# A change to a kernel

A Trainium2 kernel in raw Bass. Each change is traced through the code before it is run; then its result is given, and at the end why.

## The inputs

From the reference program:

~~~python
kernel_name = 'mk_decoder_preln_d1_seqx_r4_2c1977'
~~~

The reference program's inputs, by name, type and shape:

~~~text
x: float32 [4, 1024, 256]
ctx_1024: float32 [4, 64, 256]
mask_Bx1x1xS2_ik0: int32 [4, 1, 1, 64]
mask_1x1xSxS2_ik0: int32 [1, 1, 1024, 64]
L0_attn_q_proj_w: float32 [256, 256]
L0_attn_k_proj_w: float32 [256, 256]
L0_attn_v_proj_w: float32 [256, 256]
L0_attn_b_proj_w: float32 [4, 256]
L0_attn_q_conv_w: float32 [256, 4]
L0_attn_k_conv_w: float32 [256, 4]
L0_attn_v_conv_w: float32 [256, 4]
L0_attn_fir_short_w: float32 [4, 64, 3]
L0_attn_fir_long_w: float32 [4, 64, 31]
L0_attn_fg_w1: float32 [256, 448]
L0_attn_fg_b1: float32 [256]
L0_attn_fg_w2: float32 [4, 256]
L0_attn_fg_b2: float32 [4]
L0_attn_logit_temp: float32 [1]
L0_attn_o_norm_w: float32 [64]
L0_attn_o_proj_w: float32 [256, 256]
L0_xattn_Wq: float32 [256, 256]
L0_xattn_bq: float32 [256]
L0_xattn_Wk: float32 [256, 256]
L0_xattn_bk: float32 [256]
L0_xattn_Wv: float32 [256, 256]
L0_xattn_bv: float32 [256]
L0_ffn_gate_w: float32 [8, 256]
L0_ffn_lb_bias: float32 [8]
L0_ffn_expert_gate_w: float32 [8, 128, 256]
L0_ffn_expert_up_w: float32 [8, 128, 256]
L0_ffn_expert_down_w: float32 [8, 256, 128]
L0_ffn_shared_gate_w: float32 [256, 256]
L0_ffn_shared_up_w: float32 [256, 256]
L0_ffn_shared_down_w: float32 [256, 256]
~~~

## The kernel

This version passes the check below. Parts that the changes do not touch are left out, as marked.

~~~python
from contextlib import ExitStack
from itertools import cycle
import numpy as np
import concourse.bass as bass
from concourse import mybir
ALU = mybir.AluOpType
ACT = mybir.ActivationFunctionType
AX = mybir.AxisListType
F32 = mybir.dt.float32
BF16 = mybir.dt.bfloat16
I32 = mybir.dt.int32
P = 128
B, L, D = 4, 1024, 256
G = 2
GT = L // G
T = GT // P
NG = B * G
H, DH = 4, 64
HT = T * H
CK = D // P
CONV, FS, FL = 4, 3, 31
XH, XD, S2 = 16, 16, 64
NPAIR = XH // 2
E, EI = 8, 128
ES = 10
NEG = -1.0e9
MIN_LOCAL = 0.05
LEVELS = (1, 2, 4, 8, 16, 32, 64)
QB = 32
NQ = P // QB
HALF = QB // 2
NBLK = L // QB
# ... lines 33 to 45 stand in the diff
SLOTS = 256 * P
AHEAD = 6
ROW = D + 2
YS = 8
assert E * max(REGION) + E - 1 <= 256
def columns(spec):
    at, out = 0, {}
    for name, width in spec:
        out[name] = (at, at + width)
        at += width
    return out, at
CONST, NCONST = columns([("ident", P), ("lower", P), ("upper", P)] + [(f"level{s}", P) for s in LEVELS]
                        + [("eye64", DH), ("headsel", 2), ("mean_s", P), ("mean_l", P), ("ones", P),
                           ("head16", 8), ("eye32", 32), ("before", E * E), ("past", 32)])
PARAM, NPARAM = columns([("conv", 6 * CONV), ("fir_s", CK * FS), ("fir_l", CK * FL), ("fg_b1", CK),
                         ("bq", CK), ("bk", CK), ("bv", D), ("fg_b2", 4), ("lb", E), ("temp", 1), ("onorm", 1)])
WEIGHT, NWEIGHT = columns([("k", CK * D), ("q", CK * D), ("v", CK * D), ("beta", CK * H), ("fg1", 4 * D),
                           ("fg2", CK * 4), ("o", CK * D), ("route", CK * E), ("xq", CK * D), ("xk", CK * D),
                           ("xv", CK * D)])
PER_GROUP = {
    "hs_stats_ready": 1, "hs_rstd_ready": 1, "hs_rows_ready": 1, "hs_stored": 16, "halo_ready": 1,
    "first_tap": 6, "conv_ready": 6, "act_ready": 6, "squares_ready": 4, "rnorm_ready": 1,
    "v_stored": 16, "v_spread": 2,
    "v_loaded": 16, "hs_loaded": 16, "long_loaded": 16,
    "gram_ready": 16, "diag_ready": 16, "units_ready": 1, "solved": 1, "diag_cleared": 4, "rows_ready": 8,
    "compact_ready": 1, "blocks_ready": 1, "short_done": 2, "delta_ready": 4, "exp_ready": 1, "gate_ready": 2,
    "mix_ready": 2, "osq_ready": 2, "oms_ready": 2, "orms_ready": 2, "on_ready": 1,
    "x_stats_ready": 2, "x_rstd_ready": 2, "x_rows_ready": 2, "mask_ready": 1, "top_ready": 8, "x2_ready": 1,
    "rows_added": 1, "scores_ready": 1, "prefix_ready": 1, "slots_ready": 1,
}
PER_BATCH = {"ctx_loaded": 48, "kblk_ready": 1, "kq0_stored": 16, "kq1_stored": 16, "kq0_loaded": 16,
             "kq1_loaded": 16, "long0_stored": 16, "long1_stored": 16, "long2_stored": 16, "long3_stored": 16}
def decoder(nc, x, ctxT, pad_row, pad_col, sub, subT, const_d, param_d, weight_d, ffn_d, out, x2_d, xnT_d):
    es = ExitStack()
    with es:
        def sb(name, shape, dt=F32):
            return es.enter_context(nc.sbuf_tensor(name, shape, dt))
        sems = {}
        def sem(name):
            if name not in sems:
                sems[name] = es.enter_context(nc.semaphore(name))
            return sems[name]
        banks = [es.enter_context(nc.psum_tensor(f"bank{i}", [P, 512], F32)) for i in range(8)]
        bank_filled = [sem(f"bank{i}_filled") for i in range(8)]
        bank_drained = [sem(f"bank{i}_drained") for i in range(8)]
        hs_d = nc.dram_tensor("hs_T", (NG, P, CK, GT), F32, kind="Internal").ap()
        kq_d = nc.dram_tensor("kq_T", (NG, P, 2, 2, GT), F32, kind="Internal").ap()
        v_d = nc.dram_tensor("v_T", (B, P, CK, FS - 1 + L), F32, kind="Internal").ap()
        long_d = nc.dram_tensor("long_T", (NG, P, CK, GT), F32, kind="Internal").ap()
        taps_d = nc.dram_tensor("taps", (CK, P, 2, EXT), F32, kind="Internal").ap()
        slots_x = [nc.dram_tensor(f"slots_x{h}", (SLOTS, ROW), F32, kind="Internal").ap() for h in range(PARTS)]
        results = nc.dram_tensor("results", (2 * NG * GT + TILE0[PARTS] * P, D), F32, kind="Internal").ap()
        LV0, LV1 = CONST["level1"][0], CONST[f"level{LEVELS[-1]}"][1]
        const = sb("const", [P, NCONST - (LV1 - LV0)])
        param = sb("param", [P, NPARAM])
        wt = sb("wt", [P, NWEIGHT])
        def cst_at(n):
            return CONST[n][0] - (LV1 - LV0 if CONST[n][0] >= LV1 else 0)
        def cst(n, rows=slice(0, P)):
            return const[rows, cst_at(n):cst_at(n) + CONST[n][1] - CONST[n][0]]
        def prm(n, i=0, w=None):
            a = PARAM[n][0] + i
            return param[:, a:(a + w) if w else PARAM[n][1]]
        def wgt(n, c, width):
            a = WEIGHT[n][0] + c * width
            return wt[:, a:a + width]
        ident_b = sb("ident_b", [P, P], BF16)
        ones_b = sb("ones_b", [P, P], BF16)
        minus_half = sb("minus_half", [P, 32])
        eps = sb("eps", [P, 2, 8])
        rtemp = sb("rtemp", [P, 8])
        zeros = sb("zeros", [P, CK, FS - 1])
        spare = sb("spare", [P, 1])
        pad_row_ = sb("rows_of_no_token", [P, ROW])
        start32 = sb("start32", [P, HALF, QB])
        xt = sb("xt", [P, G, T, D])
        stats, mv, rstd = ([sb(f"{n}_{i}", [P, T] + w) for i in ("hs", "x")]
                           for n, w in (("stats", [6]), ("mv", [2]), ("rstd", [])))
        st = sb("st", [P, NG, T, 12])
        rn = sb("rn", [P, NG, T, 8])
# ... lines 126 to 223 left out
        tile_e = take(TILE0[PARTS])
        spill = take(TILE0[PARTS])
# ... lines 226 to 271 left out
        S = wt[:, T * 2 * P:T * 2 * P + 4 * P].rearrange("p (s i c) -> p s i c", s=2, i=2)
        assert T * 2 * P + 4 * P <= WEIGHT["beta"][0]
        def window(M, at, width=P):
# ... lines 275 to 334 left out
        def _(pe):
# ... lines 336 to 737 left out
            def tile_experts(h):
                pe.wait_ge(sem("tiles_ready"), h + 1)
                for k in range((NTILE[h] + 7) // 8):
                    w_ = pe.value_load(words[h][0:1, NWORD3 + k:NWORD3 + k + 1], min_val=0, max_val=8 ** 8 - 1)
                    for j in range(8):
                        if 8 * k + j < NTILE[h]:
                            tile_w[TILE0[h] + 8 * k + j] = (w_ >> (3 * j)) & 7
# ... lines 745 to 765 left out
            def tile_step(n):
                if n + 1 == TILE0[1]:
                    tile_experts(1)
                if n + 2 < TILE0[2]:
                    rows_turned(n + 2)
                if 0 <= n + 1 < TILE0[2]:
                    gate_and_up(n + 1)
                if 0 <= n < TILE0[2]:
# ... lines 774 to 810 left out
            steps(TILE0[2] + 1 - at_step[0])
        @block.scalar
        def _(act):
# ... lines 814 to 1022 left out
            def tile_experts(h):
                act.wait_ge(sem("tiles_ready"), h + 1)
                for k in range((NTILE[h] + 7) // 8):
                    w_ = act.value_load(words[h][0:1, NWORD3 + k:NWORD3 + k + 1], min_val=0, max_val=8 ** 8 - 1)
                    for j in range(8):
                        if 8 * k + j < NTILE[h]:
                            tile_w[TILE0[h] + 8 * k + j] = (w_ >> (3 * j)) & 7
# ... lines 1030 to 1035 left out
            def tile_step(n):
                if n + 2 == TILE0[1]:
                    tile_experts(1)
                if n + 2 < TILE0[2]:
                    rows_turned(n + 2)
                    weights(n + 2)
                if 0 <= n + 1 < TILE0[2]:
# ... lines 1043 to 1063 left out
            steps(TILE0[2] + 1 - at_step[0])
        @block.gpsimd
        def _(pool):
# ... lines 1067 to 1113 left out
            def tile_tables():
# ... lines 1115 to 1124 left out
                numbers(spill, [[P, TILE0[PARTS]]], base=2 * NG * GT, channel=1)
# ... lines 1126 to 1137 left out
                        pool.indirect_dma_start(
                            slots_x[PART[i]][:, :],
                            bass.IndirectOffsetOnAxis(ap=slot_at[:, i * T + t, k:k + 1], axis=0),
                            xn_f[:, t, :], None).then_inc(sem(f"scattered{PART[i]}"), 16)
            def pads(h, between=None):
                pool.wait_ge(sem("tiles_ready"), h + 1)
                for e in range(E):
                    if between:
                        between(1)
                    pool.indirect_dma_start(
                        slots_x[h][:, :], bass.IndirectOffsetOnAxis(ap=pad_at[h][:, e:e + 1], axis=0),
                        pad_row_[:, :], None).then_inc(sem(f"padded{h}"), 16)
            def front_rows(i):
                pool.wait_ge(sem("scales_ready"), 2 if i else 1)
                if i:
                    for t in range(T):
                        drained(pool, f"solve{t}{NQ - 1}.{i - 1}")
                kvi = kvt[i % 2]
                for t in range(T):
                    drained(pool, f"kv{t}.{i}")
                    hh = slice(t * H, (t + 1) * H)
                    done(pool.tensor_tensor(Y[:, hh, 0:64], kvi[:, t, 256:512].rearrange("p (h c) -> p h c", h=H),
                                            rb[:, i, t, :].unsqueeze(2).broadcast_to([P, H, DH]), ALU.mult),
                         "rows_ready")
                    done(pool.tensor_tensor(Y[:, hh, 64:128], kvi[:, t, 0:256].rearrange("p (h c) -> p h c", h=H),
                                            sc[:, i, t, :].unsqueeze(2).broadcast_to([P, H, DH]), ALU.mult),
                         "rows_ready")
            def front_solve(i):
                if i:
                    pool.wait_ge(sem("compact_ready"), i)
                if i == 0:
                    pool.wait_ge(start_loaded, 16 * N_START)
                own.link(pool.tensor_copy(rows32, start32[:, :, :]))
                if i >= 2:
                    pool.wait_ge(sem("rows_ready"), 8 * i + 8)
                elif i:
                    pool.wait_ge(sem("tables_made"), N_TABLES_MADE)
                if i:
                    pool.wait_ge(sem("blocks_ready"), i)
                for t in range(T):
                    hh = slice(t * H, (t + 1) * H)
                    pool.wait_ge(sem("gram_ready"), HT * i + H * (t + 1))
                    for r in range(NQ):
                        rr = slice(QB * r, QB * r + QB)
                        done(pool.tensor_copy(diag[rr, :, hh], A[rr, hh, rr].rearrange("p h j -> p j h")),
                             "diag_ready")
                        pool.wait_ge(sem("diag_ready"), HT * i + H * t + r + 1)
            def front_cleared(i):
                for r in range(NQ):
                    rr = slice(QB * r, QB * r + QB)
                    done(pool.memset(A[rr, :, rr], 0.0), "diag_cleared")
                    pool.wait_ge(sem("diag_cleared"), 4 * i + r + 1)
            def front_steps(i, x=None):
                pool.wait_ge(sem("units_ready"), i + 1)
                for k in range(QB - 1, 0, -1):
                    m0 = k // 2
                    nm = HALF - m0
                    tmp = rank1[:, 0:nm * k].rearrange("p (m j) -> p m j", m=nm)
                    own.link(pool.tensor_tensor(tmp, rows32[:, m0:, k].unsqueeze(2).broadcast_to([P, nm, k]),
                                                units[:, 0:k, k].unsqueeze(1).broadcast_to([P, nm, k]), ALU.mult))
                    ins = pool.tensor_tensor(rows32[:, m0:, 0:k], rows32[:, m0:, 0:k], tmp, ALU.subtract)
                    if k > 1:
                        own.link(ins)
                    else:
                        done(ins, "solved")
                    if k == 20 and x is not None:
                        norm_scale(1, "x", 2 * x + 2)
            def body(i, x, ahead):
                if x is not None:
                    norm_scale(1, "x", 2 * x + 1)
                if i >= 2:
                    scatter(i - 2)
                if i == FIRST[1] + 1:
                    pads(0)
                if i == 0:
                    front_solve(1)
                    front_steps(1)
                    front_rows(1)
                elif ahead:
                    front_rows(i + 1)
                    if i >= 2:
                        h = PART[i - 2]
                        pool.wait_ge(sem(f"scattered{h}"), 32 * T * (i - 1 - FIRST[h]))
                    front_solve(i + 1)
                    front_steps(i + 1, x)
                elif x is not None:
                    norm_scale(1, "x", 2 * x + 2)
                for k in range(2):
                    pool.wait_ge(sem("oms_ready"), 2 * i + k + 1)
                    hh = slice(k * HT // 2, (k + 1) * HT // 2)
                    done(pool.tensor_tensor(orn[:, hh], oss[:, hh], minus_half[:, hh], ALU.pow), "orms_ready")
                if ahead:
                    front_cleared(i + 1)
            front_solve(0)
            pool.sem_inc(sem("first_rows_set"), 1)
            front_cleared(0)
            rnorm(NG - 1)
            front_rows(0)
            pool.wait_ge(sem("long_ready"), NG)
            pool.memset(Tf, 0.0).then_inc(setup_main, 1)
            pool.wait_ge(sem("long_ready"), CK * NG)
            tile_tables()
            for i in range(NG):
                body(i, i - 1 if i else None, i + 1 < NG)
            placed_ = [0]
            def place(k_):
                for _ in range(k_):
                    n = placed_[0]
                    placed_[0] += 1
                    drained(pool, f"y.{n}")
                    pool.wait_ge(sem("dest_ready"), n + 1)
                    pool.indirect_dma_start(
                        results[:, :], bass.IndirectOffsetOnAxis(ap=dest[:, n % YS:n % YS + 1], axis=0),
                        ys[:, n % YS, :], None).then_inc(sem(f"ys{n % YS}_stored"), 16)
            norm_scale(1, "x", 2 * NG - 1)
            scatter(NG - 2)
            place(20)
            norm_scale(1, "x", 2 * NG)
            place(6)
            scatter(NG - 1)
            pads(PARTS - 1, place)
            place(TILE0[PARTS] - placed_[0])
        @block.vector
        def _(dve):
            V = dve
            dve.wait_ge(tables_loaded, 16 * N_TABLES)
            n_setup = [0]
            def once(ins):
                n_setup[0] += 1
                ins.then_inc(setup_dve, 1)
                dve.wait_ge(setup_dve, n_setup[0])
            once(V.scalar_tensor_tensor(rtemp[:, 0:1], prm("temp"), -1.0, prm("temp"), ALU.mult, ALU.max))
            own = Steps(dve, "dve_step")
            step, after, link = own.step, own.after, own.link
            dve.wait_ge(setup_pool, N_POOL_SETUP)
            def norm_stats(i, rows, tag):
                for t in range(T):
                    last = step(V.bn_stats(stats[i][:, t, :], rows[:, t, :]))
                after(last)
                V.memset(spare[:, :], 0.0)
                for t in range(T):
                    last = V.bn_aggr(mv[i][:, t, :], stats[i][:, t, :])
                done(last, f"{tag}_stats_ready")
            def norm_rows(i, dst, rows, tag, k):
                dve.wait_ge(sem(f"{tag}_rstd_ready"), k)
                for t in range(T):
                    last = V.tensor_scalar(dst[:, t, :], rows[:, t, :], mv[i][:, t, 0:1], rstd[i][:, t:t + 1],
                                           ALU.subtract, ALU.mult)
                done(last, f"{tag}_rows_ready")
            def hidden_stats(i):
                dve.wait_ge(sem(f"x{i % G}_loaded"), 16 * (i // G + 1))
                norm_stats(0, xt[:, i % G, :, :], "hs")
            def hidden_rows(i):
                if i:
                    drained(dve, f"hsT0.{i - 1}")
                    drained(dve, f"hsT1.{i - 1}")
                norm_rows(0, xn_hs, xt[:, i % G, :, :], "hs", i + 1)
            def halo(i):
                if i % G:
                    done(V.tensor_copy(pre[:, :, 0:CONV - 1], pre[:, :, GT:GT + CONV - 1]), "halo_ready")
                else:
                    done(V.memset(pre[:, :, 0:CONV - 1], 0.0), "halo_ready")
            def conv(i, j):
                k = 6 * i + j
                dve.wait_ge(sem("first_tap"), k + 1)
                at = PARAM["conv"][0] + j * CONV
# ... lines 1304 to 1388 left out
                dve.wait_ge(sem("diag_ready"), HT * (i + 1))
# ... lines 1390 to 1413 left out
            def cross(i):
# ... lines 1415 to 1488 left out
                def rows3():
                    if i:
                        h = PART[i - 1]
                        dve.wait_ge(sem(f"scattered{h}"), 32 * T * (i - FIRST[h]))
# ... lines 1493 to 1516 left out
            def ranks(i):
# ... lines 1518 to 1525 left out
                link(V.tensor_tensor(flat, flat, cst("before").unsqueeze(1).broadcast_to([P, T, E * E]), ALU.mult))
# ... lines 1527 to 1529 left out
                if i != FIRST[PART[i]]:
# ... lines 1531 to 1539 left out
            def slots(i):
# ... lines 1541 to 1544 left out
                if i + 1 == FIRST[PART[i] + 1]:
# ... lines 1546 to 1560 left out
            def tiles(h, pause=lambda: None):
# ... lines 1562 to 1568 left out
                link(V.tensor_tensor(earlier, cst("before").rearrange("p (e f) -> p e f", e=E),
                                     n_tiles.unsqueeze(1).broadcast_to([P, E, E]), ALU.mult))
# ... lines 1571 to 1578 left out
                step(V.tensor_copy(tile_e[:, TILE0[h]:TILE0[h + 1]], tile_of[:, 0, 0:NTILE[h]]))
# ... lines 1580 to 1594 left out
            def body(i, x, ahead):
# ... lines 1596 to 1666 left out
                if i == FIRST[1] + 1:
# ... lines 1668 to 1797 left out
            def tile_step(n):
                if 0 <= n + 1 < TILE0[2]:
                    product(n + 1)
                if 0 <= n < TILE0[2]:
                    result(n)
                if n in PIECES:
# ... lines 1804 to 1885 left out
            steps(TILE0[2] + 1 - at_step[0])
            combines(NG * T - combined[0])
        @block.sync
        def _(sp):
# ... lines 1890 to 1966 left out
            for n in ("kq0_stored", "kq1_stored") + tuple(f"long{k}_stored" for k in range(4)):
# ... lines 1968 to 2030 left out
            def tile_rows(h):
                sp.wait_ge(sem("tiles_ready"), h + 1)
                for k in range((NTILE[h] + 2) // 3):
                    w_ = sp.value_load(words[h][0:1, k:k + 1], min_val=0, max_val=256 ** 3 - 1)
                    for j in range(3):
                        tile_at[TILE0[h] + 3 * k + j] = (w_ >> (8 * j)) & 255
            def load_tile(n):
# ... lines 2038 to 2040 left out
                sp.dma_start(xin[:, n % 8, :], slots_x[n >= TILE0[1]][bass.ds(tile_at[n] * P, P), :])\
                    .then_inc(sem(f"xin{n % 8}_loaded"), 16)
            fetched = [0]
            def fetch(k_):
                for _ in range(k_):
# ... lines 2046 to 2049 left out
                    if j == FIRST[h] * T:
                        for k in range(YS):
                            sp.wait_ge(sem(f"ys{k}_stored"), 16 * len(range(k, TILE0[h + 1], YS)))
# ... lines 2053 to 2070 left out
            for n in range(TILE0[2]):
                if n + AHEAD == TILE0[1]:
                    part_ready(1)
                if n + AHEAD < TILE0[2]:
                    load_tile(n + AHEAD)
                if n == TILE0[1] + 5:
                    fetch(2 * T)
                while 2 * T <= fetched[0] < FIRST[1] * T and PIECES[fetched[0] - 2 * T] + 4 < n:
                    fetch(1)
                if T * stored + T - 1 < len(PIECES) and PIECES[T * stored + T - 1] + 4 < n:
# ... lines 2081 to 2169 left out
~~~

## The check

Each version is built for the chip and then run in the instruction-level simulator with its race detector on. The run must end, and the outputs must be finite and agree with the reference within bounds. A version can fail by a data race, a semaphore race, a deadlock, NaN or inf, wrong values, a read of memory that it has not written, or a refusal by the build. The simulator fills memory that was never written with NaN and refuses most reads of bytes that still belong to an earlier tile.

## Change 1, to the kernel above

~~~diff
--- before.py
+++ after.py
@@ -33,13 +33,13 @@
 GB = GT // QB
 EXT = 2 * QB
 PARTS = 2
-FIRST = (0, 6, NG)
+FIRST = (0, 5, NG)
 LEN = tuple(FIRST[h + 1] - FIRST[h] for h in range(PARTS))
 PART = tuple(h for h in range(PARTS) for _ in range(LEN[h]))
 REGION = tuple(LEN[h] * T + 1 for h in range(PARTS))
 NTILE = tuple(LEN[h] * T * 2 + E - 1 for h in range(PARTS))
 TILE0 = (0, NTILE[0], NTILE[0] + NTILE[1])
-PIECES = tuple(s for s in range(TILE0[1] + 6, TILE0[2] + 1))
+PIECES = tuple(s for s in range(TILE0[1] + 6, TILE0[2] + 1))[:FIRST[1] * T]
 NWORD3 = (max(NTILE) + 2) // 3
 NWORD8 = (3 * NWORD3 + 7) // 8
 NLEVEL = T * max(LEN)
~~~

### Trace

1. The diff has two hunks of meaning.
 - `FIRST = (0, 5, NG)` moves group 5 to part 1. It touches LEN, PART, REGION, NTILE, TILE0, NWORD3, NWORD8, NLEVEL, `slots_x[PART[i]]`, `scattered{h}`, `padded{h}`, and the body where `pads(0)` and the Vector twin run.
 - `PIECES` is cut to `FIRST[1] * T` entries. It touches the combine steps, the fetches and the stores.

2. Numbers: T = 4, NG = 8.
 - Before: LEN (6,2), REGION (25,9), NTILE (55,23), TILE0 (0,55,78), NWORD3 19, NWORD8 8.
 - After: LEN (5,3), REGION (21,13), NTILE (47,31), TILE0 (0,47,78), NWORD3 16, NWORD8 6.
 - The assert gives 8*21+7 = 175 <= 256. The total of 78 tiles, hence `results` and `spill`, is unchanged. The maxima shrink, so no space sum is needed.

3. Do the packed words still cover the tiles? SP reads (47+2)//3 = 16 words for part 0 and 11 for part 1, both within NWORD3. PE and Activation read 6 and 4 words from NWORD3 on; 16+6 = 22 holds them. The surplus `tile_at[47]` from part 0 is replaced by part 1's k = 0 when `part_ready(1)` reloads, if it calls `tile_rows(1)`. Part 1 now assigns `tile_at[79]`, where the passing code reached 78, already past the last tile. The container's declaration is left out. No load uses index 78 or 79.

4. Scatter counts. One `scatter(i)` issues 2*T = 8 DMAs, so 128. At Pool `body(6)`: h = PART[4] = 0, wait 32*4*5 = 640, which is scatters 0 to 4 exactly. At `body(5)`: PART[3], 512. Vector `rows3` for i = 6: h = PART[5] = 1, 32*4*1 = 128, met by `scatter(5)`. For i = 7: 256, met by `scatter(6)`. Each wait equals all increments issued by then, as the Trainium skill's DMA page requires for landed data. This closes.

5. `pads(0)` now runs in `body(6)`, after `scatter(4)`, the last of part 0. Its first line waits `tiles_ready` >= 1. Could this deadlock? Formerly it ran in `body(7)` with `ahead` false; now `front_rows(7)`, `front_solve(7)` and `front_steps(7, 5)` follow it. If Vector waits for `solved` or `diag_ready` of group 7 before `tiles(0)`, both engines stop. Vector's own condition `if i == FIRST[1] + 1:` moves with it to body 6, and slots of group 4 must exist before `scatter(4)` there. The Vector lines before that condition are left out. The passing order already puts `tiles(0)` ahead of the Vector waits for `orms_ready` of the same body and imposes nothing on the group-ahead work. This stays open, with no printed line showing the cycle.

6. Part 1's tables. Pool does `place(20)`, `place(6)`, `scatter(7)`, then `pads(1, place)`, which waits `tiles_ready` >= 2 with 26 tiles placed. With YS = 8, Vector can be at most near tile 34 when it issues `tiles(1)`, since the passing version gets through there. PE needs it at n = 46, Activation at n = 45, SP at n = 41. SP has loaded through tile 46 by then, so 34 steps are fed. No cycle.

7. Ring counts. 47 % 8 = 7 and 55 % 8 = 7. For k = 7 the fetch wait is 16*5 (tiles 7 to 39); tile 47 is the next user of that slot. For k = 0: 16*6 (0 to 40). These cover all of part 0. Later increments only raise the values, after the earlier ones of that slot if result reuse waits on the store; that line is left out and its period is unchanged.

8. PIECES: range(53, 79) has 26 entries, cut to 53..72, 20 pieces. Without the cut, piece 20 would fall in part 1, whose fetch waits for all 78 tiles' stores. The cut closes that. SP at n = 52 fetches 8 after loading tile 58; the first combine is at step 53. At n = 58, `PIECES[0] + 4 = 57 < 58` fetches j = 8 for step 61. The last, fetched = 19, uses PIECES[11] = 64 at n = 69, needed at step 72. Index stays below 20.

9. Stores: `T * stored + T - 1 < 20` allows five groups; the last has PIECES[19] + 4 = 76 < 77, so it goes at n = 77. Its combine is at step 72. Vector then finishes 32-20 = 12 pieces with `combines(NG * T - combined[0])`. SP's tail starts with fetched 20 as before, but stored 5 rather than 3; the tail lines are left out, though both counts are variables.

10. Weighing: every printed scatter, word and ring count follows FIRST, and the PIECES cut removes the one wait that a larger list would create. The riskiest new access is Pool's `pads(0)` in body 6 before `front_rows(7)`, covered by Vector's matching condition `if i == FIRST[1] + 1:` so far as is printed. A deadlock there is the chief remaining danger, then a scratch overlap in `tiles(0)`. The forecast is that the version passes.

Verdict before the run: it passes the check (chance of passing: 66 in 100).

### Result

The version failed with a data race.

~~~text
RaceCondition: Serialization hazard (Pool instruction with Q7 core 2 reading SBUF partitions 32-47 then Pool instruction with Q7 core 0 reading SBUF partitions 32-47): the earlier instruction completes at semaphore $195 >= 128 and engine Pool has only waited for $195 >= 0 when the current instruction issues; two Q7 cores both reading, or both writing, the same 16 SBUF partitions at the same time can corrupt data and hang the Pool engine (seen on trn2 hardware). Make the Pool engine wait for the earlier instruction's completion before it issues the current one.
Earlier instruction:
I-11860 :  PL DMACopy out=[dt.float32@slots_x0_set:[[258, 32768], [1, 258]]] in=[dt.float32@rows_of_no_token_set:[[258, 128], [1, 258]], dt.int32@arena_set+33238:[[33800, 128], [1, 1]], R[Pool_last_index_11858]] queue=qPoolDynamic mode=Copy oob_is_err=True cce_op=AluOpType.bypass single_packet=False ant_dge_precooked=False  update:S[padded0]+=16
Current instruction:
I-11887 :  PL TensorCopy wait:S[diag_ready]>=113 out=[dt.float32@arena_set+1100032:[[33800, 32], [16, 32], [1, 4]]] in=[dt.float32@arena_set+1089824:[[33800, 32], [1, 32], [128, 4]]]  update:S[diag_ready]++1
~~~

## Trying a fix

The message sets the eighth DMA of `pads(0)`, which brings `padded0` to 8 * 16 = 128, against a Pool `tensor_copy` into `diag`. Its wait, `diag_ready` >= 113 = 16 * 7 + 1, places it in `front_solve(7)`, t = 0, r = 1: it starts at partition 32, so core 0 reads partitions 32-47, while core 2 reads them for the full-height DMA. `FIRST[1] = 5` moves `pads(0)` from `body(7)`, where no group work is ahead, to `body(6)`, before `front_solve(7)`. The existing wait there covers `scattered0` only. This repair makes Pool wait for all eight pad DMAs before the first quadrant copy. Beside the `scattered` wait, `front_rows(7)`, which starts at partition 0, can still run first. `pads(1)` has no quadrant work after it.

~~~diff
--- before.py
+++ after.py
@@ -1219,4 +1219,6 @@
                         h = PART[i - 2]
                         pool.wait_ge(sem(f"scattered{h}"), 32 * T * (i - 1 - FIRST[h]))
+                    if i == FIRST[1] + 1:
+                        pool.wait_ge(sem("padded0"), 16 * E)
                     front_solve(i + 1)
                     front_steps(i + 1, x)
~~~

In `body(6)` the wait for 128 counts every increment of `padded0`, so all eight DMAs are complete before the quadrant copies and the later `front_cleared(7)`. The DMAs are already issued and need nothing further from Pool, so no cycle arises, and no space is added. The remaining risk is a second fault hidden by the first: an overlap of `tiles(0)` scratch with the work of body 6, or a combine in left-out lines. Neither shows in the printed lines, so a pass is likelier. Chance of passing: 80 in 100.

The patched version passed the check.

The pass confirms that the added wait removes the reported hazard and that no second fault shows in this check; the patched version was not run on a chip. The patch cures the fault with a real ordering in one body. It gives up the overlap of the eight pad DMAs with `front_solve(7)` and what follows it on Pool, while `front_rows(7)` may still overlap them. The wait is needed only before the copy with `r` = 1, the first that starts at a nonzero partition; the copy with `r` = 0 starts at partition 0, as the DMA does. No other printed place needs the same wait.

## Why change 1 failed

The rule comes from the message: Pool must have waited for an instruction's completion before it issues another where two different Q7 cores would both read, or both write, the same 16 partitions. In the passing kernel `pads(0)` ran in the last body, with `ahead` false, so no `front_solve` or `front_cleared` came after it. Two cores on the same 16 partitions is a real trn2 hazard; whether this pair overlaps in time was not run.

The trace in hindsight. Step 5 went wrong. It saw that `front_rows(7)`, `front_solve(7)` and `front_steps(7, 5)` now follow `pads(0)`, but asked only whether a deadlock could arise, never whether two instructions on Pool's own queue needed a wait between them.

Step 4 had the clue: it counted the `scattered{h}` wait correctly, but only asked whether it could be met, not why it stands right before `front_solve`. It covers scatters, and `pads(0)` issues the same kind of DMA on another semaphore, which no printed Pool line of the failing version waits for.

Step 10 named this very place as the riskiest and closed it with Vector's condition `if i == FIRST[1] + 1:`, which orders nothing between two Pool instructions.

The tile, word, scatter and `PIECES` numbers, recounted, hold.

To carry over. When a change moves a Pool indirect DMA ahead of other Pool work, list the later Pool instructions in which a different Q7 core would read partitions that the DMA's cores read, or write partitions that they write (after a full-height DMA, look at operands that start at a nonzero partition), and check that Pool has waited for that DMA's completion first; here the wait on the sibling semaphore `scattered0`, whose scatters were issued before `pads(0)`, does not cover it.
